# A change to a kernel

A Trainium2 kernel in raw Bass. Each change is traced through the code before it is run; then its result is given, and at the end why.

## The inputs

The reference program's inputs, by name, type and shape:

~~~text
x: float32 [128, 64, 512]
cond_2048: float32 [128, 512]
L0_cond_coupling: float32 [512, 512]
L0_cond_bias: float32 [512]
L1_cond_W_emb: float32 [512, 1024]
L1_cond_b_emb: float32 [1024]
L1_cond_g_norm: float32 [512]
L1_cond_W_qkv: float32 [512, 1536]
L1_cond_g_q: float32 [32]
L1_cond_g_k: float32 [32]
L1_cond_W_out: float32 [512, 512]
~~~

## The kernel

This version passes the check below. Parts that the changes do not touch are left out, as marked.

~~~python
from contextlib import ExitStack
import numpy as np
import concourse.bass as bass
from concourse import mybir
F32 = mybir.dt.float32
F32R = mybir.dt.float32r
I32 = mybir.dt.int32
ALU = mybir.AluOpType
ACT = mybir.ActivationFunctionType
AX = mybir.AxisListType
P = 128
DT, EPSILON, ALPHA, BETA, CLAMP = 0.01, 0.08, 0.7, 0.8, 20.0
HEADS, EPS = 16, 1e-6
STAGES = 4
P_SHIFT = ALPHA / BETA
def rk4_weights():
    q1, q2, q3, q4, p, drive = np.eye(6)
    half = 0.5 * DT
    def dp(q, p_stage):
        return EPSILON * (q - BETA * p_stage)
    p2 = p + half * dp(q1, p)
    p3 = p + half * dp(q2, p2)
# ... lines 23 to 30 left out
    step = [half, half, DT, DT / 6.0]
    return step, [[float(v) for v in b] for b in base], [float(v) for v in p_next]
def fhn_attention_kernel(nc, x, cond, coupling, bias, w_emb, b_emb, g_norm, w_qkv, g_q, g_k, w_out, out):
    B, T, N = x.shape
    C = N // P
    D = N // HEADS
    HG = P // D
    G = HEADS // HG
    HP = HEADS // 2
    PAIRS = B * T // P
    assert B == P and 2 * T == P and C * P == N and G == C
    A_STEP, BASE, P_NEXT = rk4_weights()
    Q1, Q2, Q3, Q4, PP, DR = range(6)
    NEWTON_STEPS = 3
    ROOT_OPS = 4 + 3 * NEWTON_STEPS
    COMBOS = 11
    x1_scratch = nc.dram_tensor("x1_scratch", (B, T, N), F32, kind="Internal").ap()
    qk_scratch = nc.dram_tensor("qk_scratch", (B, T, 2 * N), F32, kind="Internal").ap()
    v_scratch = nc.dram_tensor("v_scratch", (B, 2, T, N), F32, kind="Internal").ap()
    with ExitStack() as ctx:
        def sb(name, shape, dt=F32):
            return ctx.enter_context(nc.sbuf_tensor(name, shape, dt))
        def sem(name):
            return ctx.enter_context(nc.semaphore(name))
        psum = ctx.enter_context(nc.psum_tensor("psum", [P, 8, 512], F32))
# ... lines 56 to 64 left out
        emb_bias = sb("emb_bias", [P, 2 * N])
        gq_col = sb("gq_col", [P, 1])
        gk_col = sb("gk_col", [P, 1])
        gqk_col = sb("gqk_col", [P, 1])
        condT = sb("condT", [P, C, P])
        stage_w = sb("stage_w", [P, C, 3 * N])
# ... lines 71 to 78 left out
        p_state = sb("p_state", [P, N])
# ... lines 80 to 115 left out
        qk_norm = qk_row
        KT_diag = staged[:, 8 * N:12 * N].rearrange("p (g b h k) -> p g b h k", g=G, b=2, h=HG)
        PT = base_all[:, 0:2 * N].rearrange("p (h n) -> p h n", h=HP)
        shifted = base_all[:, 2 * N:4 * N].rearrange("p (h k) -> p h k", h=HEADS)
# ... lines 120 to 122 left out
        QT = sb("QT", [P, G, P])
# ... lines 124 to 127 left out
        o_row, y_copy, oT_hi, oT_lo = xn, xg, xnT_hi, xnT_lo
        cond_in, couple_in, wqkv_in, wout_in, wemb_in, rows_in, gcols_in = (
            sem(n) for n in ("cond_in", "couple_in", "wqkv_in", "wout_in", "wemb_in", "rows_in", "gcols_in"))
        ident_zero, ident_ready, zeros_ready = sem("ident_zero"), sem("ident_ready"), sem("zeros_ready")
        coupT_ready, coup_hi_ready, coup_split = sem("coupT_ready"), sem("coup_hi_ready"), sem("coup_split")
        condT_done, condT_copied = sem("condT_done"), sem("condT_copied")
        emb_done, emb_read, emb_step = sem("emb_done"), sem("emb_read"), sem("emb_step")
        wqkv_hi_ready, wqkv_split = sem("wqkv_hi_ready"), sem("wqkv_split")
        wout_hi_ready, wout_split = sem("wout_hi_ready"), sem("wout_split")
        bias_ready, gqk_ready, gqk_step = sem("bias_ready"), sem("gqk_ready"), sem("gqk_step")
        q_ready, qT_ready, tanh_hi_ready, tanh_ready, tanh_lo_ready, coupled = (
            sem(n) for n in ("q_ready", "qT_ready", "tanh_hi_ready", "tanh_ready", "tanh_lo_ready", "coupled"))
        sq_ready, cube_ready, b_ready, combos = sem("sq_ready"), sem("cube_ready"), sem("b_ready"), sem("combos")
        drive_ready, drive_s_ready, p_s_ready, q1_s_ready = (
            sem(n) for n in ("drive_ready", "drive_s_ready", "p_s_ready", "q1_s_ready"))
# ... lines 143 to 162 left out
        def rows(t):
            return bass.ds(t, 1)
        block = ctx.enter_context(nc.Block())
        @block.sync
        def _(sp):
# ... lines 168 to 176 left out
            for k in range(2):
                sp.dma_start(wemb_nat[1 + k], wemb_rows[:, 2 * k:2 * k + 2, N:2 * N]).then_inc(wemb_in, 16)
            for h in range(HG):
                sp.dma_start(gq_col[h * D:(h + 1) * D, :], g_q.unsqueeze(1)).then_inc(gcols_in, 16)
                sp.dma_start(gk_col[h * D:(h + 1) * D, :], g_k.unsqueeze(1)).then_inc(gcols_in, 16)
            sp.wait_ge(coupT_ready, C)
            sp.dma_start(wqkv_nat, w_qkv.rearrange("(c p) n -> p c n", c=C)).then_inc(wqkv_in, 16)
            sp.wait_ge(emb_done, 1)
            sp.dma_start(wout_f32[:, :, :], w_out.rearrange("(c p) n -> p c n", c=C)).then_inc(wout_in, 16)
            def load_x(t, k):
                sp.wait_ge(x1_ready, t - 1)
                sp.dma_start(x_in[k][:, :], x[:, rows(t), :].rearrange("b o n -> b (o n)")).then_inc(x_loaded[k], 16)
            def store_x1(t):
                sp.wait_ge(x1_ready, t + 1)
                sp.dma_start(x1_scratch[:, rows(t), :].rearrange("b o n -> b (o n)"), x1[:, :]).then_inc(x1_stored, 16)
            def store_qk(t):
                sp.wait_ge(qk_copied, t + 1)
                sp.dma_start(qk_scratch[:, rows(t), :].rearrange("b o n -> b (o n)"), qk_row[:, :]).then_inc(qk_stored, 16)
            def store_v(t):
                sp.wait_ge(v_ready, t + 1)
                sp.dma_start(v_scratch[:, :, rows(t), :].rearrange("b e o n -> b e (o n)"), v_row[:, :, :]).then_inc(v_stored, 16)
            def step(t, k, ahead=True):
                if ahead:
                    load_x(t + 1, 1 - k)
                store_x1(t - 1)
                store_qk(t - 2)
                store_v(t - 2)
# ... lines 204 to 218 left out
            def tile_of(a, i):
                return a[bass.ds(i, 1)]
            def load_qk(i, k):
                sp.dma_start(qk_in[k], tile_of(qk_tok, i).rearrange("o p n -> (o p) n")).then_inc(qk_loaded[k], 16)
            def load_vx(i, k):
                sp.dma_start(v_in[k], tile_of(v_tok, i).rearrange("o p b n -> (o p) b n")).then_inc(v_loaded[k], 16)
                sp.dma_start(x1_in[k][:, :], tile_of(x1_tok, i).rearrange("o p n -> (o p) n")).then_inc(x1_loaded[k], 16)
            def store_y(i, k):
                sp.wait_ge(y_ready, i + 1)
                sp.dma_start(tile_of(y_tok, i).rearrange("o p n -> (o p) n"), y_row[k]).then_inc(y_stored[k], 16)
            def refill_qk(i, k):
                sp.wait_ge(qkn_ready, i - 1)
                load_qk(i, k)
# ... lines 232 to 239 left out
            def steady(i, k, qk=True, first=False, store=True):
                if qk:
                    refill_qk(i + 4, k)
                if not first:
                    sp.wait_ge(O_ready, i)
                    sp.wait_ge(resid_ready, i)
                load_vx(i + 1, 1 - k)
                if store:
                    store_y(i - 2, k)
# ... lines 249 to 260 left out
        def _(pe):
            def couple(n):
                for c in range(C):
                    if c == 0:
                        pe.wait_ge(tanh_hi_ready, n + 1)
                    pe.matmul(ps_couple, tanh_hi[:, c * P:(c + 1) * P], couple_hi[:, c, :], start=(c == 0), stop=False)
                for c in range(C):
                    pe.matmul(ps_couple, tanh_hi[:, c * P:(c + 1) * P], couple_lo[:, c, :], start=False, stop=False)
                for c in range(C):
                    if c == 0:
                        pe.wait_ge(tanh_lo_ready, n + 1)
                    mm = pe.matmul(ps_couple, tanh_lo[:, c * P:(c + 1) * P], couple_hi[:, c, :], start=False, stop=(c == C - 1))
                mm.then_inc(coupled, 1)
            def transpose_q(src, ready, count):
                pe.wait_ge(ready, count)
                for c in range(C):
                    mm = pe.transpose(ps_qT[:, c * P:(c + 1) * P], src[:, c * P:(c + 1) * P], ident[:, :])
                mm.then_inc(qT_ready, 1)
            PRODUCTS = [(a, w, c) for a, w in ((xnT_hi, wqkv_hi), (xnT_hi, wqkv_lo), (xnT_lo, wqkv_hi)) for c in range(C)]
# ... lines 280 to 297 left out
            def transpose_xn(t):
                pe.wait_ge(xn_ready, t + 1)
                for c in range(C):
                    mm = pe.transpose(ps_xnT[:, c * P:(c + 1) * P], xn[:, c * P:(c + 1) * P], ident[:, :])
                mm.then_inc(xnT_ready, 1)
# ... lines 303 to 311 left out
            mm.then_inc(condT_done, 1)
            pe.wait_ge(coup_split, C)
            transpose_q(q[0], q_ready, 1)
            def embed(j):
                half, c = divmod(j, C)
                if j == 0:
                    pe.wait_ge(wemb_in, 48)
                    pe.wait_ge(condT_copied, 1)
                w = wemb_nat[0][:, c, :] if half == 0 else wemb_nat[1 + c // 2][:, c % 2, :]
                mm = pe.matmul(psum[:, 5 + half, :], condT[:, c, :], w,
                               start=(c == 0), stop=(c == C - 1))
                if c == C - 1:
                    mm.then_inc(emb_done, 1)
            BEFORE, AFTER = (5, 5, 5, 5), (5, 2, 5, 4)
            FIRST = (BEFORE[2] + AFTER[2] + BEFORE[3] + AFTER[3], 36 - BEFORE[1] - AFTER[1], 0, BEFORE[2] + AFTER[2])
            assert FIRST[0] + BEFORE[0] + AFTER[0] == FIRST[1]
            def step(t, ahead, fill_two, fill_one, fill_embed=False):
                n = t * STAGES
                for s in range(STAGES):
                    couple(n + s)
                    lo, mid, hi = FIRST[s], FIRST[s] + BEFORE[s], FIRST[s] + BEFORE[s] + AFTER[s]
                    fill = fill_two if s < 2 else fill_one
                    of = t - 2 if s < 2 else t - 1
                    if fill:
                        project(of, lo, mid)
                    if fill_embed:
                        embed(2 * s)
                    if s < STAGES - 1:
                        transpose_q(q[s + 1], q_ready, n + s + 2)
                    elif ahead:
                        transpose_q(qraw, combos, COMBOS * (t + 1) + 1)
                    if fill:
                        project(of, mid, hi)
                    if fill_embed:
                        embed(2 * s + 1)
                    if s == 1 and fill_one:
                        transpose_xn(t - 1)
            assert 2 * STAGES == 2 * C
            step(0, True, False, False, fill_embed=True)
            step(1, True, False, True)
            step(2, True, True, True)
            step(3, True, True, True)
            with pe.Fori(2, T // 2 - 1) as m:
                for k in range(2):
                    step(m * 2 + k, True, True, True)
            step(T - 2, True, True, True)
            step(T - 1, False, True, True)
            project(T - 2, FIRST[0], 36)
            transpose_xn(T - 1)
            project(T - 1, 0, 36)
            def transpose_qk(i):
                pe.wait_ge(qkn_ready, i + 1)
                for g in range(G):
                    pe.transpose(ps_QT[:, g * P:(g + 1) * P], qk_norm[:, g * P:(g + 1) * P], ident[:, :])
                for g in range(G):
                    mm = pe.transpose(ps_KT[:, g * P:(g + 1) * P], qk_norm[:, N + g * P:N + (g + 1) * P], ident[:, :])
                mm.then_inc(QKT_ready, 1)
            def scores(i):
                pe.wait_ge(QT_copied, i + 1)
                pe.wait_ge(KT_copied, i + 1)
                for g in range(G):
                    for b in range(2):
                        mm = pe.matmul(ps_S[b * T:(b + 1) * T, g * HG * T:(g + 1) * HG * T],
                                       QT[:, g, b * T:(b + 1) * T],
                                       KT_diag[:, g, b, :, :].rearrange("p h k -> p (h k)"), start=True, stop=True)
                    if g % (G // 2) == G // 2 - 1:
                        mm.then_inc(S_ready, 1)
            def transpose_probs(i):
                pe.wait_ge(probs_ready, 2 * i + 2)
                for hp in range(HP):
                    mm = pe.transpose(ps_PT[:, hp * P:(hp + 1) * P],
                                      probs[:, 2 * hp:2 * hp + 2, :].rearrange("p h k -> p (h k)"), ident[:, :])
                mm.then_inc(PT_ready, 1)
            def attend(i, k, m, first):
                if not first:
                    pe.wait_ge(oT_lo_ready, i)
                pe.wait_ge(PT_copied, i + 1)
                pe.wait_ge(v_loaded[k], 16 * m + 16)
                for hp in range(HP):
                    for b in range(2):
                        mm = pe.matmul(ps_O[b * T:(b + 1) * T, hp * 2 * D:(hp + 1) * 2 * D],
                                       PT[:, hp, b * T:(b + 1) * T], v_in[k][:, b, hp * 2 * D:(hp + 1) * 2 * D],
                                       start=True, stop=True)
                mm.then_inc(O_ready, 1)
            def transpose_o(i):
                pe.wait_ge(o_ready, i + 1)
                for c in range(C):
                    mm = pe.transpose(ps_O[:, c * P:(c + 1) * P], o_row[:, c * P:(c + 1) * P], ident[:, :])
                mm.then_inc(oT_ready, 1)
            def project_out(i, groups, fresh=False):
                for j in groups:
                    a, w = ((oT_hi, wout_hi), (oT_hi, wout_lo), (oT_lo, wout_hi))[j]
                    if j == 0:
                        if not fresh:
                            pe.wait_ge(Y_copied, i)
                        pe.wait_ge(oT_hi_ready, i + 1)
                    if j == 2:
                        pe.wait_ge(oT_lo_ready, i + 1)
                    for c in range(C):
                        mm = pe.matmul(ps_Y, a[:, c, :], w[:, c, :], start=(j == 0 and c == 0), stop=(j == 2 and c == C - 1))
                    if j == 2:
                        mm.then_inc(Y_ready, 1)
            def pair(i, k, m, first=False, fresh=False, score=True, qk=True):
                if score:
                    scores(i + 1)
                attend(i, k, m, first)
                if not first:
                    project_out(i - 1, (0,), fresh)
                if qk:
                    transpose_qk(i + 2)
                if not first:
                    project_out(i - 1, (1, 2))
                transpose_o(i)
                if score:
                    transpose_probs(i + 1)
            pe.wait_ge(qk_copied, T)
            pe.wait_ge(v_ready, T)
            transpose_qk(0)
            scores(0)
            transpose_qk(1)
            transpose_probs(0)
            pe.wait_ge(wout_split, 1)
            pair(0, 0, 0, first=True)
            pair(1, 1, 0, fresh=True)
            with pe.Fori(1, PAIRS // 2 - 1) as m:
                for k in range(2):
                    pair(m * 2 + k, k, m)
            pair(PAIRS - 2, 0, PAIRS // 2 - 1, qk=False)
            pair(PAIRS - 1, 1, PAIRS // 2 - 1, score=False, qk=False)
            project_out(PAIRS - 1, (0, 1, 2))
        @block.scalar
        def _(act):
            def square_q(n, src):
                act.wait_ge(q_ready, n + 1)
                act.activation(ps_cube, src, ACT.Square).then_inc(sq_ready, 1)
            def tanh(n):
                act.wait_ge(qT_ready, n + 1)
                act.activation(tanh_hi[:, :], ps_qT, ACT.Tanh).then_inc(tanh_hi_ready, 1)
                act.activation(ps_tanh, ps_qT, ACT.Tanh).then_inc(tanh_ready, 1)
            def scale_drive(t, first=False):
                act.wait_ge(drive_ready, t + 1)
                if not first:
                    act.wait_ge(pd_ready, 4 * t)
                for n, f in enumerate((BASE[0][DR], BASE[2][DR], BASE[3][DR])):
                    o = act.activation(drive_s[n][:, :], drive[:, :], ACT.Copy, scale=f)
                o.then_inc(drive_s_ready, 1)
            def scale_p(t, lo, hi, first=False):
                if lo == 0:
                    act.wait_ge(combos, COMBOS * t - 2 if not first else 1)
                for s in range(lo, hi):
                    if s == 3 and not first:
                        act.wait_ge(pd_ready, 4 * t)
                    act.activation(p_s[s], p_state[:, :], ACT.Copy, scale=BASE[s][PP]).then_inc(p_s_ready, 1)
            def scale_q1(t, lo, hi, first=False):
                if lo == 1 and not first:
                    act.wait_ge(base_ready, 4 * t)
                for s in range(lo, hi):
                    act.activation(q1_s[s - 1][:, :], q[0][:, :], ACT.Copy, scale=BASE[s][Q1]).then_inc(q1_s_ready, 1)
            def square_x1(t):
                act.wait_ge(x1_ready, t + 1)
                act.activation(sq_dump, x1[:, :], ACT.Square, accum_out=sumsq[:, :]).then_inc(sumsq_ready, 1)
            def copy_qk(t, first=False):
                act.wait_ge(qkv_done, 3 * t + 2)
                if first:
                    act.wait_ge(emb_done, 2)
                else:
                    act.wait_ge(qk_stored, 16 * t)
                act.activation(qk_row[:, :], psum[:, 5:7, :].rearrange("p a n -> p (a n)"), ACT.Copy).then_inc(qk_copied, 1)
            def split_xnT(t):
                act.wait_ge(xnT_ready, t + 1)
                act.activation(xnT_hi[:, :, :].rearrange("p c n -> p (c n)"), ps_xnT, ACT.Copy).then_inc(xnT_hi_ready, 1)
            def copy_v(t, first=False):
                act.wait_ge(qkv_done, 3 * t + 3)
                if not first:
                    act.wait_ge(v_stored, 16 * t)
                else:
                    act.wait_ge(zeros_ready, 1)
                v = ps_qkv[2].rearrange("p (h e d) -> p h e d", e=2, d=D)
                for e in range(2):
                    o = act.activation(v_row[:, e, :].rearrange("p (h e d) -> p h e d", e=2, d=D)[:, :, e, :],
                                       v[:, :, e, :], ACT.Copy)
                o.then_inc(v_ready, 1)
            for c in range(C):
                act.wait_ge(coupT_ready, c + 1)
                act.activation(couple_hi[:, c, :], psum[:, c, :], ACT.Copy).then_inc(coup_hi_ready, 1)
            act.wait_ge(condT_done, 1)
            act.activation(condT[:, :, :].rearrange("p c n -> p (c n)"), psum[:, 4, :], ACT.Copy).then_inc(condT_copied, 1)
            act.wait_ge(coup_split, C)
            scale_p(0, 0, 3, first=True)
            scale_drive(0, first=True)
            def step(t, last, fill_two, fill_one, two_first=False, first=False, between=None):
                n = t * STAGES
                tanh(n)
                square_q(n, q[0][:, :])
                scale_q1(t, 1, 2, first)
                scale_p(t, 3, 4, first)
                if fill_one:
                    square_x1(t - 1)
                scale_q1(t, 2, 3)
                if between:
                    between(0)
                square_q(n + 1, q[1][:, :])
                tanh(n + 1)
                scale_q1(t, 3, 4)
                if between:
                    between(1)
                if fill_two:
                    copy_qk(t - 2, two_first)
                square_q(n + 2, q[2][:, :])
                tanh(n + 2)
                if fill_one:
                    split_xnT(t - 1)
                if between:
                    between(2)
                if fill_two:
                    copy_v(t - 2, two_first)
                square_q(n + 3, q[3][:, :])
                tanh(n + 3)
                if not last:
                    scale_p(t + 1, 0, 1)
                    scale_drive(t + 1)
                    scale_p(t + 1, 1, 3)
            def hi_wqkv(part):
                cols = slice(part * N, (part + 1) * N)
                act.wait_ge(wqkv_in, 16)
                act.activation(wqkv_hi[:, :, cols], wqkv_nat[:, :, cols], ACT.Copy).then_inc(wqkv_hi_ready, 1)
            step(0, False, False, False, first=True)
            step(1, False, False, True, between=hi_wqkv)
            step(2, False, True, True, two_first=True)
            step(3, False, True, True)
            with act.Fori(2, T // 2 - 1) as m:
                for k in range(2):
                    step(m * 2 + k, False, True, True)
            step(T - 2, False, True, True)
            step(T - 1, True, True, True)
            square_x1(T - 1)
            copy_qk(T - 2)
            copy_v(T - 2)
            split_xnT(T - 1)
            act.wait_ge(wout_in, 16)
            act.activation(wout_hi[:, :, :], wout_f32[:, :, :], ACT.Copy).then_inc(wout_hi_ready, 1)
            copy_qk(T - 1)
            copy_v(T - 1)
            def copy_KT(i):
                act.wait_ge(QKT_ready, i + 1)
                for h in range(HG):
                    r = slice(h * D, (h + 1) * D)
                    o = act.activation(KT_diag[r, :, :, h, :], ps_KT[r, :].rearrange("p (g b k) -> p g b k", g=G, b=2), ACT.Copy)
                o.then_inc(KT_copied, 1)
            def scale_QT(i):
                act.activation(QT[:, :, :].rearrange("p g n -> p (g n)"), ps_QT, ACT.Copy, scale=gqk_col[:, 0:1]).then_inc(QT_copied, 1)
            def square_qk(i, k, m, first=False):
                act.wait_ge(qk_loaded[k], 16 * m + 16)
                if not first:
                    act.wait_ge(qk_sum_ready, i)
                act.activation(qk_sq, qk_in[k], ACT.Square).then_inc(qk_sq_ready, 1)
            def exp(i, first=False):
                if not first:
                    act.wait_ge(PT_ready, i)
                    act.wait_ge(sum_ready, 2 * i)
                for half in range(2):
                    h = slice(half * HP, (half + 1) * HP)
                    act.wait_ge(shifted_ready, 2 * i + half + 1)
                    act.activation(probs[:, h, :], shifted[:, h, :], ACT.Exp).then_inc(probs_ready, 1)
            def copy_PT(i):
                act.wait_ge(PT_ready, i + 1)
                act.activation(base_all[:, 0:2 * N], ps_PT, ACT.Copy).then_inc(PT_copied, 1)
            def split_oT(i):
                act.wait_ge(oT_ready, i + 1)
                act.activation(oT_hi[:, :, :].rearrange("p c n -> p (c n)"), ps_O, ACT.Copy).then_inc(oT_hi_ready, 1)
            def copy_Y(i, first=False):
                act.wait_ge(Y_ready, i + 1)
                if not first:
                    act.wait_ge(y_ready, i)
                act.activation(y_copy[:, :], ps_Y, ACT.Copy).then_inc(Y_copied, 1)
            def pair(i, k, m, score=True, qk=True, square=True, first=False, fresh=False):
                if score:
                    exp(i + 1)
                if qk:
                    copy_KT(i + 2)
                    scale_QT(i + 2)
                split_oT(i)
                if square:
                    square_qk(i + 4, k, m + 2)
                if score:
                    copy_PT(i + 1)
                if not first:
                    copy_Y(i - 1, fresh)
            square_qk(0, 0, 0, first=True)
            square_qk(1, 1, 0)
            act.wait_ge(zeros_ready, 2)
            act.wait_ge(gqk_ready, 1)
            copy_KT(0)
            scale_QT(0)
            square_qk(2, 0, 1)
            exp(0, first=True)
            copy_KT(1)
            scale_QT(1)
            copy_PT(0)
            square_qk(3, 1, 1)
            pair(0, 0, 0, first=True)
            pair(1, 1, 0, fresh=True)
            with act.Fori(1, PAIRS // 2 - 2) as m:
                for k in range(2):
                    pair(m * 2 + k, k, m)
            for i in range(PAIRS - 4, PAIRS - 2):
                pair(i, i % 2, i // 2, square=False)
            pair(PAIRS - 2, 0, 0, qk=False, square=False)
            pair(PAIRS - 1, 1, 0, score=False, qk=False, square=False)
            copy_Y(PAIRS - 1)
        @block.vector
        def _(dve):
            stt = dve.scalar_tensor_tensor
            def cube(n, src):
                dve.wait_ge(sq_ready, n + 1)
                stt(ps_cube, ps_cube, -3.0, src, ALU.add, ALU.mult).then_inc(cube_ready, 1)
            def tanh_split(n):
                dve.wait_ge(tanh_ready, n + 1)
                dve.tensor_tensor(tanh_lo[:, :], ps_tanh, tanh_hi[:, :].bitcast(F32), ALU.subtract).then_inc(tanh_lo_ready, 1)
            def b_of(n, s):
                dve.wait_ge(cube_ready, n + 1)
                stt(b_term[:, :], ps_cube, -A_STEP[s] / 3.0, base[s][:, :], ALU.mult, ALU.add).then_inc(b_ready, 1)
            def combine(dst, src, w, add):
                return stt(dst[:, :], src[:, :], w, add[:, :], ALU.mult, ALU.add)
            def next_q(n, s, dst, done):
                dve.wait_ge(b_ready, n + 1)
                dve.wait_ge(coupled, n + 1)
                stt(dst[:, :], ps_couple, A_STEP[s], b_term[:, :], ALU.mult, ALU.add).then_inc(done, 1)
            def norm_x(t):
                dve.wait_ge(rms_ready, t + 1)
                stt(xg[:, :], x1[:, :], rms[:, 0:1], gs_row[:, :], ALU.mult, ALU.mult).then_inc(xg_ready, 1)
            def split_xnT(t):
                dve.wait_ge(xnT_hi_ready, t + 1)
                flat = "p c n -> p (c n)"
                dve.tensor_tensor(xnT_lo[:, :, :].rearrange(flat), ps_xnT, xnT_hi[:, :, :].bitcast(F32).rearrange(flat),
                                  ALU.subtract).then_inc(xnT_lo_ready, 1)
            dve.wait_ge(cond_in, 16)
            dve.tensor_copy(q[0][:, :], q[1][:, :]).then_inc(q_ready, 1)
            dve.tensor_scalar(p_state[:, :], q[1][:, :], -P_SHIFT, None, ALU.add).then_inc(combos, 1)
            dve.wait_ge(rows_in, 48)
            dve.tensor_scalar(bias_row[:, :], bias_row[:, :], -P_SHIFT, None, ALU.add).then_inc(bias_ready, 1)
            for c in range(C):
                dve.wait_ge(coup_hi_ready, c + 1)
                dve.tensor_tensor(couple_lo[:, c, :], psum[:, c, :], couple_hi[:, c, :].bitcast(F32), ALU.subtract).then_inc(coup_split, 1)
            dve.wait_ge(gcols_in, 16 * 2 * HG)
            dve.tensor_tensor(gqk_col[:, :], gq_col[:, :], gk_col[:, :], ALU.mult).then_inc(gqk_step, 1)
            dve.wait_ge(gqk_step, 1)
            dve.tensor_scalar(gqk_col[:, :], gqk_col[:, :], float(D) * float(D) ** -0.5, None, ALU.mult).then_inc(gqk_ready, 1)
            def scale_and_shift():
                dve.wait_ge(emb_done, 2)
                dve.tensor_tensor(shift_row[:, :], psum[:, 6, :], emb_bias[:, N:2 * N], ALU.add).then_inc(emb_read, 1)
                dve.tensor_tensor(emb_bias[:, 0:N], psum[:, 5, :], emb_bias[:, 0:N], ALU.add).then_inc(emb_read, 1)
                dve.wait_ge(emb_read, 2)
                stt(gs_row[:, :], emb_bias[:, 0:N], 1.0, gs_row[:, :], ALU.add, ALU.mult).then_inc(emb_step, 1)
                dve.wait_ge(emb_step, 1)
                dve.tensor_scalar(gs_row[:, :], gs_row[:, :], float(np.sqrt(N)), None, ALU.mult).then_inc(emb_step, 1)
                dve.wait_ge(emb_step, 2)
            def lo_wqkv(part):
                cols = slice(part * N, (part + 1) * N)
                dve.wait_ge(wqkv_hi_ready, part + 1)
                dve.tensor_tensor(wqkv_lo[:, :, cols], wqkv_nat[:, :, cols], wqkv_hi[:, :, cols].bitcast(F32),
                                  ALU.subtract).then_inc(wqkv_split, 1)
            def step(t, fill_one, between=(None,) * STAGES):
                n = t * STAGES
                c0 = COMBOS * t + 1
                if fill_one:
                    dve.wait_ge(combos, c0)
                dve.tensor_scalar(p_sum[:, :], p_state[:, :], P_NEXT[PP], None, ALU.mult).then_inc(combos, 1)
                dve.wait_ge(combos, c0 + 1)
                dve.wait_ge(q_ready, n + 1)
                combine(p_sum, q[0], P_NEXT[Q1], p_sum).then_inc(combos, 1)
                tanh_split(n)
                cube(n, q[0][:, :])
                dve.wait_ge(base_ready, 4 * t + 1)
                b_of(n, 0)
                if between[0]:
                    between[0]()
                next_q(n, 0, q[1], q_ready)
                dve.wait_ge(q_ready, n + 2)
                dve.wait_ge(combos, c0 + 2)
                combine(p_sum, q[1], P_NEXT[Q2], p_sum).then_inc(combos, 1)
                cube(n + 1, q[1][:, :])
                tanh_split(n + 1)
                dve.wait_ge(base_ready, 4 * t + 2)
                b_of(n + 1, 1)
                if fill_one:
                    norm_x(t - 1)
                dve.wait_ge(base_ready, 4 * t + 3)
                combine(base[2], q[1], BASE[2][Q2], base[2]).then_inc(combos, 1)
                if between[1]:
                    between[1]()
                next_q(n + 1, 1, q[2], q_ready)
                dve.wait_ge(combos, c0 + 3)
                dve.wait_ge(q_ready, n + 3)
                combine(p_sum, q[2], P_NEXT[Q3], p_sum).then_inc(combos, 1)
                cube(n + 2, q[2][:, :])
                tanh_split(n + 2)
                dve.wait_ge(combos, c0 + 4)
                b_of(n + 2, 2)
                if fill_one:
                    split_xnT(t - 1)
                dve.wait_ge(base_ready, 4 * t + 4)
                combine(base[3], q[1], BASE[3][Q2], base[3]).then_inc(combos, 1)
                if between[2]:
                    between[2]()
                next_q(n + 2, 2, q[3], q_ready)
                dve.wait_ge(q_ready, n + 4)
                dve.wait_ge(combos, c0 + 5)
                combine(p_sum, q[3], P_NEXT[Q4], p_sum).then_inc(combos, 1)
                cube(n + 3, q[3][:, :])
                dve.wait_ge(combos, c0 + 7)
                dve.wait_ge(p_s_ready, 4 * t + 4)
                dve.tensor_scalar(p_state[:, :], p_sum[:, :], CLAMP - P_SHIFT, -CLAMP - P_SHIFT, ALU.min, ALU.max).then_inc(combos, 1)
                dve.wait_ge(combos, c0 + 6)
                combine(base[3], q[2], BASE[3][Q3], base[3]).then_inc(combos, 1)
                tanh_split(n + 3)
                dve.wait_ge(combos, c0 + 9)
                combine(base[3], q[3], BASE[3][Q4], base[3]).then_inc(combos, 1)
                dve.wait_ge(combos, c0 + 10)
                b_of(n + 3, 3)
                if between[3]:
                    between[3]()
                next_q(n + 3, 3, qraw, combos)
                dve.wait_ge(combos, c0 + 11)
                if fill_one:
                    dve.wait_ge(x1_ready, t)
                dve.tensor_scalar(q[0][:, :], qraw[:, :], CLAMP, -CLAMP, ALU.min, ALU.max).then_inc(q_ready, 1)
            step(0, False)
            step(1, True, between=(scale_and_shift, lambda: lo_wqkv(0), lambda: lo_wqkv(1), lambda: lo_wqkv(2)))
            with dve.Fori(1, T // 2) as m:
                for k in range(2):
                    step(m * 2 + k, True)
            norm_x(T - 1)
            split_xnT(T - 1)
            dve.wait_ge(wout_hi_ready, 1)
            dve.tensor_tensor(wout_lo[:, :, :], wout_f32[:, :, :], wout_hi[:, :, :].bitcast(F32), ALU.subtract).then_inc(wout_split, 1)
            def sum_qk(i):
                dve.wait_ge(qk_sq_ready, i + 1)
                dve.tensor_reduce(head_sum[:, :], qk_sq.rearrange("p (h d) -> p h d", d=D), AX.X, ALU.add).then_inc(qk_sum_ready, 1)
            def head_root(i, lo=0, hi=ROOT_OPS):
                r0 = ROOT_OPS * i
                for j in range(lo, hi):
                    if j == 0:
                        dve.wait_ge(qk_sum_ready, i + 1)
                        o = dve.tensor_scalar(head_eps[:, :], head_sum[:, :], D * EPS, None, ALU.add)
                    elif j == 1:
                        o = dve.tensor_scalar(head_half[:, :], head_sum[:, :], D * EPS, -0.5, ALU.add, ALU.mult)
                    elif j == 2:
                        dve.wait_ge(qk_root, r0 + 1)
                        o = dve.tensor_scalar(head_tmp[:, :].bitcast(I32), head_eps[:, :].bitcast(I32), 1, None,
                                              ALU.logical_shift_right)
                    elif j == 3:
                        dve.wait_ge(qk_root, r0 + 3)
                        if not (isinstance(i, int) and i == 0):
                            dve.wait_ge(qkn_ready, i)
                        o = dve.tensor_scalar(head_rms[:, :].bitcast(I32), head_tmp[:, :].bitcast(I32), -1.0,
                                              float(0x5F3759DF), ALU.mult, ALU.add)
                    else:
                        dve.wait_ge(qk_root, r0 + j)
                        if j % 3 == 1:
                            o = dve.tensor_tensor(head_tmp[:, :], head_rms[:, :], head_rms[:, :], ALU.mult)
                        elif j % 3 == 2:
                            o = dve.tensor_tensor(head_tmp[:, :], head_tmp[:, :], head_half[:, :], ALU.mult)
                        else:
                            o = stt(head_rms[:, :], head_tmp[:, :], 1.5, head_rms[:, :], ALU.add, ALU.mult)
                    o.then_inc(qk_root, 1)
            S = ps_S.rearrange("p (h k) -> p h k", k=T)
            halves = [slice(half * HP, (half + 1) * HP) for half in range(2)]
            def row_max(i, half):
                h = halves[half]
                dve.wait_ge(S_ready, 2 * i + half + 1)
                dve.tensor_reduce(neg_max[:, h], S[:, h, :], AX.X, ALU.max, negate=True).then_inc(max_ready, 1)
            def shift(i, half):
                h = halves[half]
                dve.wait_ge(max_ready, 2 * i + half + 1)
                dve.tensor_tensor(shifted[:, h, :], S[:, h, :], neg_max[:, h].unsqueeze(2).to_broadcast([P, HP, T]),
                                  ALU.add).then_inc(shifted_ready, 1)
            def sum_probs(i, half):
                h = halves[half]
                dve.wait_ge(probs_ready, 2 * i + half + 1)
                dve.tensor_reduce(row_sum[:, h], probs[:, h, :], AX.X, ALU.add).then_inc(sum_ready, 1)
            def invert_sum(i):
                dve.wait_ge(sum_ready, 2 * i + 2)
                dve.reciprocal(row_rcp[:, :], row_sum[:, :]).then_inc(rcp_ready, 1)
            def norm_o(i, first=False):
                dve.wait_ge(rcp_ready, i + 1)
                dve.wait_ge(O_ready, i + 1)
                if not first:
                    dve.wait_ge(resid_ready, i)
                dve.tensor_tensor(o_row[:, :].rearrange("p (h d) -> p h d", d=D), ps_O.rearrange("p (h d) -> p h d", d=D),
                                  row_rcp[:, :].unsqueeze(2).to_broadcast([P, HEADS, D]), ALU.mult).then_inc(o_ready, 1)
            def split_oT(i):
                dve.wait_ge(oT_hi_ready, i + 1)
                flat = "p c n -> p (c n)"
                dve.tensor_tensor(oT_lo[:, :, :].rearrange(flat), ps_O, oT_hi[:, :, :].bitcast(F32).rearrange(flat),
                                  ALU.subtract).then_inc(oT_lo_ready, 1)
            def pair(i, score=True, root=True, first=False):
                def small(lo, hi):
                    if root:
                        head_root(i + 3, lo, hi)
                if score:
                    row_max(i + 1, 0)
                    row_max(i + 1, 1)
                    shift(i + 1, 0)
                    shift(i + 1, 1)
                if root:
                    sum_qk(i + 3)
                small(0, 2)
                norm_o(i, first)
                small(2, 3)
                if score:
                    sum_probs(i + 1, 0)
                    small(3, 4)
                    sum_probs(i + 1, 1)
                    small(4, 5)
                    invert_sum(i + 1)
                small(5, 8)
                split_oT(i)
                small(8, ROOT_OPS)
            sum_qk(0)
            head_root(0)
            sum_qk(1)
            head_root(1)
            for half in range(2):
                row_max(0, half)
                shift(0, half)
            sum_qk(2)
            head_root(2)
            sum_probs(0, 0)
            sum_probs(0, 1)
            invert_sum(0)
            pair(0, first=True)
            with dve.Fori(0, (PAIRS - 4) // 4) as m:
                for k in range(4):
                    pair(m * 4 + (k + 1))
            pair(PAIRS - 3, root=False)
            pair(PAIRS - 2, root=False)
            pair(PAIRS - 1, score=False, root=False)
        @block.gpsimd
        def _(pool):
            def add(dst, a, b):
                return pool.tensor_tensor(dst[:, :], a[:, :], b[:, :], ALU.add)
            def add_p(t, s, first=False):
                if s == 0:
                    pool.wait_ge(drive_s_ready, t + 1)
                if s == 3 and not first:
                    pool.wait_ge(b_ready, 4 * t)
                pool.wait_ge(p_s_ready, 4 * t + s + 1)
                pool.tensor_tensor(base[s], drive_s[(0, 0, 1, 2)[s]][:, :], p_s[s], ALU.add).then_inc(pd_ready, 1)
            def add_q1(t, s):
                if s == 0:
                    pool.wait_ge(q_ready, 4 * t + 1)
                    src = q[0]
                else:
                    pool.wait_ge(q1_s_ready, 3 * t + s)
                    src = q1_s[s - 1]
                pool.wait_ge(pd_ready, 4 * t + s + 1)
                add(base[s], base[s], src).then_inc(base_ready, 1)
            def make_drive(t, k, m, first=False):
                pool.wait_ge(x_loaded[k], 16 * m + 16)
                if not first:
                    pool.wait_ge(drive_s_ready, t)
                add(drive, x_in[k], bias_row).then_inc(drive_ready, 1)
            def make_x1(t, k, first=False):
                pool.wait_ge(q_ready, 4 * t + 5)
                if not first:
                    pool.wait_ge(x1_stored, 16 * t)
                add(x1, x_in[k], q[0]).then_inc(x1_ready, 1)
            def rms_x(t, first=False):
                pool.wait_ge(sumsq_ready, t + 1)
                if first:
                    pool.wait_ge(half_ready, 2)
                pool.tensor_tensor(sumsq_eps[:, :], sumsq[:, :], eps_col[:, :], ALU.add).then_inc(sumsq_eps_ready, 1)
                pool.wait_ge(sumsq_eps_ready, t + 1)
                pool.tensor_tensor(rms[:, :], sumsq_eps[:, :], minus_half[:, :], ALU.pow).then_inc(rms_ready, 1)
            def shift_x(t, first=False):
                pool.wait_ge(xg_ready, t + 1)
                if not first:
                    pool.wait_ge(xnT_ready, t)
                add(xn, xg, shift_row).then_inc(xn_ready, 1)
            pool.memset(ident[:, :], 0.0).then_inc(ident_zero, 1)
            pool.wait_ge(ident_zero, 1)
            pool.affine_select(out=ident[:, :], in_=ident[:, :], compare_op=ALU.not_equal, fill=1.0,
                               base=0, pattern=[[-1, P]], channel_multiplier=1).then_inc(ident_ready, 1)
            pool.memset(minus_half[:, :], -0.5).then_inc(half_ready, 1)
            pool.memset(eps_col[:, :], N * EPS).then_inc(half_ready, 1)
            pool.wait_ge(bias_ready, 1)
            make_drive(0, 0, 0, first=True)
            add_p(0, 0)
            add_p(0, 1)
            def step(t, k, m, last, fill_one, x_first=False):
                add_q1(t, 0)
                if fill_one:
                    make_x1(t - 1, 1 - k, x_first)
                add_q1(t, 1)
                if fill_one:
                    rms_x(t - 1, x_first)
                add_p(t, 2)
                add_q1(t, 2)
                if fill_one:
                    if x_first:
                        pool.wait_ge(emb_read, 2)
                    shift_x(t - 1, x_first)
                add_p(t, 3, first=not fill_one)
                add_q1(t, 3)
                if not last:
                    make_drive(t + 1, 1 - k, m + k)
                    add_p(t + 1, 0)
                    add_p(t + 1, 1)
# ... lines 921 to 934 left out
            def residual(i, k, m, fresh=False):
                pool.wait_ge(o_ready, i + 1)
                if not fresh:
                    pool.wait_ge(y_ready, i - 1)
                pool.wait_ge(x1_loaded[k], 16 * m + 16)
                add(resid[k], o_row, x1_in[k]).then_inc(resid_ready, 1)
            def add_y(i, k, m, fresh=False):
                pool.wait_ge(resid_ready, i + 1)
                pool.wait_ge(Y_copied, i + 1)
                if not fresh:
                    pool.wait_ge(y_stored[k], 16 * m)
                pool.tensor_tensor(y_row[k], resid[k][:, :], y_copy[:, :], ALU.add).then_inc(y_ready, 1)
            def norm_qk(i, k, first=False):
                pool.wait_ge(qk_root, ROOT_OPS * (i + 1))
                if not first:
                    pool.wait_ge(QKT_ready, i)
                pool.tensor_tensor(qk_norm[:, :].rearrange("p (h d) -> p h d", d=D), qk_in[k].rearrange("p (h d) -> p h d", d=D),
                                   head_rms[:, :].unsqueeze(2).to_broadcast([P, 2 * HEADS, D]), ALU.mult).then_inc(qkn_ready, 1)
            norm_qk(0, 0, first=True)
            norm_qk(1, 1)
            norm_qk(2, 0)
            def pair(i, k, m, fresh=False):
                residual(i, k, m, fresh=isinstance(i, int) and i == 1)
                norm_qk(i + 3, 1 - k)
                add_y(i - 1, 1 - k, m - 1 + k, fresh)
# ... lines 960 to 972 left out
_INS = ["x", "cond_2048", "L0_cond_coupling", "L0_cond_bias", "L1_cond_W_emb", "L1_cond_b_emb", "L1_cond_g_norm",
        "L1_cond_W_qkv", "L1_cond_g_q", "L1_cond_g_k", "L1_cond_W_out"]
def kernel(**inputs):
# ... lines 976 to 981 left out
    for name in _INS:
        a = _np.ascontiguousarray(inputs[name])
        arrays[f"in_{name}"] = a
        args.append(nc.dram_tensor(f"in_{name}", a.shape, _mybir.dt.from_np(a.dtype), kind="ExternalInput").ap())
    shape = inputs["x"].shape
    args.append(nc.dram_tensor("out_0", shape, _mybir.dt.float32, kind="ExternalOutput").ap())
# ... lines 988 to 991 left out
~~~

## The check

Each version is built for the chip and then run in the instruction-level simulator with its race detector on. The run must end, and the outputs must be finite and agree with the reference within bounds. A version can fail by a data race, a semaphore race, a deadlock, NaN or inf, wrong values, a read of memory that it has not written, or a refusal by the build. The simulator fills memory that was never written with NaN and refuses most reads of bytes that still belong to an earlier tile.

## Change 1, to the kernel above

~~~diff
--- before.py
+++ after.py
@@ -496,9 +496,9 @@
                 act.activation(couple_hi[:, c, :], psum[:, c, :], ACT.Copy).then_inc(coup_hi_ready, 1)
             act.wait_ge(condT_done, 1)
             act.activation(condT[:, :, :].rearrange("p c n -> p (c n)"), psum[:, 4, :], ACT.Copy).then_inc(condT_copied, 1)
-            act.wait_ge(coup_split, C)
             scale_p(0, 0, 3, first=True)
             scale_drive(0, first=True)
+            act.wait_ge(coup_split, C)
             def step(t, last, fill_two, fill_one, two_first=False, first=False, between=None):
                 n = t * STAGES
                 tanh(n)
@@ -653,10 +653,6 @@
             for c in range(C):
                 dve.wait_ge(coup_hi_ready, c + 1)
                 dve.tensor_tensor(couple_lo[:, c, :], psum[:, c, :], couple_hi[:, c, :].bitcast(F32), ALU.subtract).then_inc(coup_split, 1)
-            dve.wait_ge(gcols_in, 16 * 2 * HG)
-            dve.tensor_tensor(gqk_col[:, :], gq_col[:, :], gk_col[:, :], ALU.mult).then_inc(gqk_step, 1)
-            dve.wait_ge(gqk_step, 1)
-            dve.tensor_scalar(gqk_col[:, :], gqk_col[:, :], float(D) * float(D) ** -0.5, None, ALU.mult).then_inc(gqk_ready, 1)
             def scale_and_shift():
                 dve.wait_ge(emb_done, 2)
                 dve.tensor_tensor(shift_row[:, :], psum[:, 6, :], emb_bias[:, N:2 * N], ALU.add).then_inc(emb_read, 1)
@@ -666,6 +662,11 @@
                 dve.wait_ge(emb_step, 1)
                 dve.tensor_scalar(gs_row[:, :], gs_row[:, :], float(np.sqrt(N)), None, ALU.mult).then_inc(emb_step, 1)
                 dve.wait_ge(emb_step, 2)
+            def head_gains():
+                dve.wait_ge(gcols_in, 16 * 2 * HG)
+                dve.tensor_tensor(gqk_col[:, :], gq_col[:, :], gk_col[:, :], ALU.mult).then_inc(gqk_step, 1)
+                dve.wait_ge(gqk_step, 1)
+                dve.tensor_scalar(gqk_col[:, :], gqk_col[:, :], float(D) * float(D) ** -0.5, None, ALU.mult).then_inc(gqk_ready, 1)
             def lo_wqkv(part):
                 cols = slice(part * N, (part + 1) * N)
                 dve.wait_ge(wqkv_hi_ready, part + 1)
@@ -674,8 +675,7 @@
             def step(t, fill_one, between=(None,) * STAGES):
                 n = t * STAGES
                 c0 = COMBOS * t + 1
-                if fill_one:
-                    dve.wait_ge(combos, c0)
+                dve.wait_ge(combos, c0)
                 dve.tensor_scalar(p_sum[:, :], p_state[:, :], P_NEXT[PP], None, ALU.mult).then_inc(combos, 1)
                 dve.wait_ge(combos, c0 + 1)
                 dve.wait_ge(q_ready, n + 1)
@@ -736,7 +736,7 @@
                 if fill_one:
                     dve.wait_ge(x1_ready, t)
                 dve.tensor_scalar(q[0][:, :], qraw[:, :], CLAMP, -CLAMP, ALU.min, ALU.max).then_inc(q_ready, 1)
-            step(0, False)
+            step(0, False, between=(head_gains, None, None, None))
             step(1, True, between=(scale_and_shift, lambda: lo_wqkv(0), lambda: lo_wqkv(1), lambda: lo_wqkv(2)))
             with dve.Fori(1, T // 2) as m:
                 for k in range(2):
~~~

### Trace

1. Hunks in diff order.
 - Hunk 1, ACT: `act.wait_ge(coup_split, C)` moves from before `scale_p(0, 0, 3, first=True)` and `scale_drive(0, first=True)` to after them. Touches `p_s[0..2]`, `drive_s[0..2]`, `p_state`, `drive`, semaphores `combos`, `drive_ready`, `p_s_ready`, `drive_s_ready`, `coup_split`.
 - Hunk 2, DVE: the four-line `gqk_col` block leaves the prologue (`gcols_in`, `gqk_step`, `gqk_ready`).
 - Hunk 3, DVE: the same four lines become `head_gains()`.
 - Hunk 4, DVE: `dve.wait_ge(combos, c0)` loses its `if fill_one` guard.
 - Hunk 5, DVE: `step(0, False, between=(head_gains, None, None, None))`.

2. Hunk 1, order of accesses. What did the old wait protect? DVE's split loop reads `psum[:, c, :]` for banks 0 to 3 and `couple_hi`, and writes `couple_lo`. The two moved-ahead calls write `p_s[s]` and `drive_s[n]`. Both are read on Pool, in `pool.tensor_tensor(base[s], drive_s[...][:, :], p_s[s], ALU.add)`, and the Trainium skill's PSUM page says GpSimd cannot access PSUM, so both lie in SBUF. No PSUM bank is touched by the calls that now run beside the split.

3. Could `p_s` or `drive_s` overlap `couple_hi` or `couple_lo`? Their allocations are not printed. `couple(n)` reads `couple_hi` and `couple_lo` at every stage through the last step, while `scale_p(t + 1, ...)` and `scale_drive(t + 1)` rewrite `p_s` and `drive_s` in every step but the last. Sharing bytes would destroy the coupling weights in the passing loop, so the four are disjoint.

4. Could `p_s`, or `base[0..1]` written downstream by `add_p(0, 0)` and `add_p(0, 1)`, overlap a staging buffer of the natural coupling or of the condition? ACT still waits `coupT_ready` up to C in the `couple_hi` loop, then `condT_done` 1, before `scale_p`. Those PE transposes are thereby complete. Pool reaches `base` only after `p_s_ready` and `drive_s_ready`, which inherit that order. `coup_split` added only the completion of DVE's split, which reads `psum` and `couple_hi` and writes `couple_lo`; none of these is staging.

5. Does the first PSUM write of ACT still come after the split? `step(0, ...)` begins with `tanh(0)`, which writes `ps_tanh`; then `square_q(0, ...)` writes `ps_cube`. The moved wait stands directly before the `def step`, hence before both. PE has its own `pe.wait_ge(coup_split, C)` before `transpose_q(q[0], q_ready, 1)` and `couple(0)`. Banks 0 to 3 are released to both engines as before.

6. Does ACT now block on something that needs ACT? `scale_p(0, 0, 3, first=True)` waits `combos` 1, from `dve.tensor_scalar(p_state...)`, which needs only `cond_in`. `scale_drive` waits `drive_ready` 1, from Pool's `make_drive(0, 0, 0, first=True)`, which needs `x_loaded` 16 and `bias_ready` 1. `bias_ready` is raised by DVE before its split loop, after `rows_in` 48. The split loop needs `coup_hi_ready`, raised by ACT earlier. Then `coup_split` reaches C with no further help from ACT. The chain has no cycle.

7. Hunk 2 removes from the prologue the waits `gcols_in` and `gqk_step`. The second one also meant that an earlier DVE instruction had completed. Which reads leaned on that? The first instruction of `step(0)` reads `p_state`, written by DVE at the head of the prologue. The Trainium skill warns that DRAIN does not make a same-engine read-after-write safe, and that a semaphore is the remedy. Under the old code step 0 skipped the `combos` wait. Hunk 4 now executes `dve.wait_ge(combos, 1)`, with c0 = 11·0 + 1 = 1, and the `p_state` write is the increment that meets it. The read is ordered.

8. Other step 0 reads: `combine(p_sum, q[0], ...)` follows `combos` 2 and `q_ready` 1, the latter raised by the `q[0]` copy. `tanh_split(0)` and `cube(0)` follow `tanh_ready` and `sq_ready` from ACT. `b_of(0, 0)` follows `cube_ready` 1 and `base_ready` 1. None reads anything of the removed block. `couple_lo` and `bias_row` are not read by DVE here.

9. Can the new wait on `combos` 1 be met by another increment? At that moment only the `p_state` write has incremented it; the next increment, for `p_sum`, is issued by the same queue after the wait. The eleven of step 0 are p_sum·PP, Q1, Q2, base2, Q3, base3·q1, Q4, p_state, base3·q2, base3·q3 and qraw, ending at 12 = c0 of step 1. For t = 1, a middle t, and T − 1, `fill_one` is True, so the wait was already there and has not changed.

10. Hunks 3 and 5: `head_gains` is defined before `step(0, ...)` is called and takes no argument; `between[0]()` fits. It runs once, after `b_of(0, 0)` and before `next_q(0, 0, q[1], q_ready)`. HG column pairs give 2·HG DMAs of 16, and the wait asks for all 16·2·HG, so partial completion counts cannot satisfy it. SP issues those DMAs ahead of `sp.wait_ge(coupT_ready, C)`. Earlier SP lines are left out, but nothing printed makes them depend on DVE step 0 finishing, and the old wait stood earlier still.

11. Inside the function: the multiply increments `gqk_step`, the wait to 1 orders the in-place scale, which increments `gqk_ready`. Both semaphores have one increment in total. The neighbours, `b_of` writing `b_term` and `next_q` reading it after `b_ready` 1, do not touch `gqk_col`. No PSUM operand is involved.

12. Readers of `gqk_col`: `scale_QT` only, after `act.wait_ge(gqk_ready, 1)`, which comes after all RK4 steps on ACT. DVE raises it in step 0, so that wait cannot hang. Values are the same expression as before. `gq_col`, `gk_col` and `gqk_col` are their own `sb` tensors, so later execution meets no reuse.

13. Weighing: the riskiest new access is DVE's `p_state` read in step 0 without the `gqk_step` wait in front of it; the now unconditional `dve.wait_ge(combos, c0)` closes it. The ACT writes that run beside the split are in disjoint SBUF. No fault was found on the printed lines; the residue is the unprinted allocations. The forecast is a pass.

Verdict before the run: it passes the check (chance of passing: 95 in 100).

### Result

The version passed the check.

## Why change 1 passed

A near version failed with a data race:

~~~text
RaceCondition: Single-core race (core 0)
READ(p_state) without proper synchronization with prior op WRITE(p_state) which is DVE instruction #2, but this READ is only synchronized with DVE instructions through #0.
Prior Instruction I-2427 : DVE TensorScalarPtr out=[dt.float32@p_state_set:[[512, 128], [1, 512]]] in=[dt.float32@q2_set:[[512, 128], [1, 512]], -0.8749999999999999] op0=AluOpType.add reverse0=False op1=AluOpType.bypass reverse1=False apply_transpose=False is_tensor_scalar_addr=False is_scalar_tensor_tensor=False is_tensor_tensor_scan=False negate_second_output=False  update:S[combos]++1
[cut]
~~~

From that version to this one:

~~~diff
--- before.py
+++ after.py
@@ -676,6 +676,5 @@
                 n = t * STAGES
                 c0 = COMBOS * t + 1
-                if fill_one:
-                    dve.wait_ge(combos, c0)
+                dve.wait_ge(combos, c0)
                 dve.tensor_scalar(p_sum[:, :], p_state[:, :], P_NEXT[PP], None, ALU.mult).then_inc(combos, 1)
                 dve.wait_ge(combos, c0 + 1)
~~~

The place most easily broken is the first read of `p_state` in DVE's `step(0, ...)`: `dve.tensor_scalar(p_sum[:, :], p_state[:, :], P_NEXT[PP], ...)`. DVE wrote those bytes itself in the prologue, with `.then_inc(combos, 1)`. In the starting kernel step 0 skipped the `combos` wait under `if fill_one`. The prologue's `dve.wait_ge(gqk_step, 1)` covered the read instead: it waits for a DVE instruction issued after the `p_state` write, so the write counted as done.

Moving that block into `head_gains` places the wait after the read. The version replaces it with `dve.wait_ge(combos, c0)`, now unconditional, where c0 = 11·0 + 1 = 1; the `p_state` write is the increment that meets it.

The near version kept `if fill_one:`. Its message names the pair: a READ of `p_state` against the WRITE by DVE instruction #2, I-2427 (which updates `combos`), with the read "only synchronized with DVE instructions through #0".

The rule, from the message and the Trainium skill's VectorE page, is that queue order on DVE does not make a read-after-write safe. That page also measured that one intervening DVE op removes the staleness, and here the `bias_row` op and C splits intervene. Stale data on a chip is therefore unlikely in the near version (not run on a chip).

The trace in hindsight. The forecast was right. Step 7 decided it: it listed the removed `gqk_step` wait, named the `p_state` read that had leaned on it, and closed it with the wait on `combos` 1; the near version's message confirms exactly this pair.

One false phrase, in step 12: "Readers of `gqk_col`: `scale_QT` only". The second instruction of `head_gains` also reads it, in place, ordered by `gqk_step`, as step 11 says.

Step 4 also overstates: "`coup_split` added only the completion of DVE's split". For `scale_p` it also covered DVE's earlier `bias_row` op and the `rows_in` wait before it, since `combos` 1 covers neither. `bias_row` is read by `make_drive` in later steps while `p_s` is rewritten, so the passing loop already needs the two disjoint.

The counts hold: eleven `combos` increments in step 0, ending at 12, and 2·HG DMAs on `gcols_in`.

Steps 3 and 4 inferred unprinted allocations, and step 10 rested partly on left-out SP lines. The pass leaves no simulator fault from those doubts; it settles nothing about the chip.

To carry over. When a block with a same-engine wait is moved later, check which earlier writes of that engine the wait also covered, and that each read of them that it now follows is still covered by a wait or an explicit drain ahead of it, first iteration included.
